# A change to a kernel

A Trainium2 kernel in raw Bass. Each change is traced through the code before it is run; then its result is given, and at the end why.

## The inputs

From the reference program:

~~~python
kernel_name = 'mk_adaln_d1_jaxref_r8_1b7f66'
_drawn_inputs = setup_inputs
def setup_inputs(seed: int=0):
    np.random.seed(seed)
    _w = jnp.asarray
    def _L0_attn_setup():
        import jax, jax.numpy as jnp
        import numpy as np
        B, T, C = (2, 256, 128)
        DIM, H = (128, 16)
        HD = DIM // H
        key = jax.random.key(seed)
        ks = jax.random.split(key, 6)
        s_in = 1.0 / np.sqrt(C)
        s_proj = 1.0 / np.sqrt(DIM)
        return {'x': jax.random.normal(ks[0], (B, T, C), dtype=jnp.float32), 'Wqkv': jax.random.normal(ks[1], (C, 3 * DIM), dtype=jnp.float32) * s_in, 'bqkv': jnp.zeros((3 * DIM,), dtype=jnp.float32), 'r_sigma': jnp.float32(0.1), 'Wproj': jax.random.normal(ks[2], (DIM, C), dtype=jnp.float32) * s_proj, 'bproj': jnp.zeros((C,), dtype=jnp.float32)}
    _L0_attn_in = _L0_attn_setup()
    def _L0_ffn_setup():
        import jax, jax.numpy as jnp
        import numpy as np
        B, T, D_IN, D_OUT = (4, 256, 128, 128)
        N_EXPERTS, N_ACTIVE = (8, 2)
        key = jax.random.key(seed)
        k1, k2, k3, k4, k5 = jax.random.split(key, 5)
        s_in = 1.0 / np.sqrt(D_IN)
        x = jax.random.normal(k1, (B, T, D_IN), dtype=jnp.float32)
        w_router = jax.random.uniform(k2, (N_EXPERTS, D_IN), jnp.float32, -s_in, s_in)
        b_router = jax.random.uniform(k3, (N_EXPERTS,), jnp.float32, -s_in, s_in)
        w_experts = jax.random.uniform(k4, (N_EXPERTS, D_OUT, D_IN), jnp.float32, -s_in, s_in)
        b_experts = jax.random.uniform(k5, (N_EXPERTS, D_OUT), jnp.float32, -s_in, s_in)
        return {'x': x, 'w_router': w_router, 'b_router': b_router, 'w_experts': w_experts, 'b_experts': b_experts}
    _L0_ffn_in = _L0_ffn_setup()
    _L0_c = _w((lambda *s: np.random.randn(*s).astype(np.float32) * 0.05)(16, 128))
    _L0_wmod = _w((lambda *s: np.random.randn(*s).astype(np.float32) * 0.05)(128, 6 * 128) * 128 ** (-0.5))
    _d = {'L0_attn_x': _L0_attn_in['x'], 'L0_attn_Wqkv': _L0_attn_in['Wqkv'], 'L0_attn_bqkv': _L0_attn_in['bqkv'], 'L0_attn_r_sigma': _L0_attn_in['r_sigma'], 'L0_attn_Wproj': _L0_attn_in['Wproj'], 'L0_attn_bproj': _L0_attn_in['bproj'], 'L0_ffn_w_router': _L0_ffn_in['w_router'], 'L0_ffn_b_router': _L0_ffn_in['b_router'], 'L0_ffn_w_experts': _L0_ffn_in['w_experts'], 'L0_ffn_b_experts': _L0_ffn_in['b_experts'], 'L0_c': _L0_c, 'L0_wmod': _L0_wmod}
    _x0 = _d['L0_attn_x']
    _d['L0_attn_x'] = jax.random.normal(jax.random.fold_in(jax.random.key(seed), 1), (16, 256, 128), dtype=_x0.dtype)
    del _x0
    return _d
def setup_inputs(seed=0):
    import zlib
    import numpy as np
    out = dict(_drawn_inputs(seed))
    spreads = {'L0_attn_bqkv': (0.0, 0.1), 'L0_attn_bproj': (0.0, 0.614)}
    factors = {'L0_ffn_b_experts': 8.0}
    for name, (base, spread) in spreads.items():
        noise = np.random.default_rng([zlib.crc32(name.encode()), seed]).standard_normal(out[name].shape)
        drawn = base * np.exp(spread * noise) if base else spread * noise
        out[name] = jnp.asarray(drawn.astype(out[name].dtype))
    for name, factor in factors.items():
        out[name] = (out[name] * factor).astype(out[name].dtype)
    return out
~~~

## The kernel

This version passes the check below. Parts that the changes do not touch are left out, as marked.

~~~python
from contextlib import ExitStack
import concourse.bass as bass
from concourse import mybir
F32 = mybir.dt.float32
F32R = mybir.dt.float32r
U32 = mybir.dt.uint32
ALU = mybir.AluOpType
ACT = mybir.ActivationFunctionType
AX = mybir.AxisListType
LN_EPS = 1e-5
GATE_MIN = 0.25
def adaln_block(nc, x, w_qkv, b_qkv, sigma, w_proj, b_proj, w_router, b_router, w_experts, b_experts, cond, w_mod, out):
    NB, T, C = x.shape
    P = 128
    NT = T // P
    NE = w_router.shape[0]
    HD = 8
    H = C // HD
    R = 4
    G = H // R
    ROWS = P // R
    VH = 40
    NC = 4
    EC = NE // NC
    STEPS = NE * NT
    HE = NE // 2
    WIDE = NB - 3
    NQKV = 3 * C
    NN = 2 * R * 2 * G
    xv = x.rearrange("b (p t) c -> b p (t c)", t=NT)
    ov = out.rearrange("b (p t) c -> b p (t c)", t=NT)
    rb_dram = nc.dram_tensor("rb_rows", [NB, 3 * C], F32).ap()
    with ExitStack() as ctx:
        def sb(name, shape, dt=F32):
            return ctx.enter_context(nc.sbuf_tensor(name, shape, dt))
        def sem(name):
            return ctx.enter_context(nc.semaphore(name))
        scores = ctx.enter_context(nc.psum_tensor("scores", [P, R, NT * T], F32))
        att_ps = ctx.enter_context(nc.psum_tensor("att_ps", [P, 512], F32))
        ffn_ps = ctx.enter_context(nc.psum_tensor("ffn_ps", [P, 512], F32))
        mid_ps = ctx.enter_context(nc.psum_tensor("mid_ps", [P, 512], F32))
        qkv_ps = ctx.enter_context(nc.psum_tensor("qkv_ps", [P, 512], F32))
# ... lines 43 to 160 left out
        wet_sb = sem("wet_sb")
# ... lines 162 to 177 left out
        v_ok = sem("v_ok")
# ... lines 179 to 199 left out
        logit_ok = sem("logit_ok")
# ... lines 201 to 212 left out
        acc_step = sem("acc_step")
# ... lines 214 to 218 left out
        last_step = sem("last_step")
        last_ok = sem("last_ok")
        def has(b):
            return 0 <= b < NB
        def f_bank(b, c):
            if b <= NB - 4:
                return ((att_ps, qkv_ps, ffn_ps, att_ps) if b < NB - 4 else (qkv_ps, ffn_ps, qkv_ps, ffn_ps))[c][:, :]
            if b == NB - 3:
                return (qkv_ps, ffn_ps)[c % 2][:, :]
            if b == NB - 2:
                return (qkv_ps[:, :], scores[:, 0, :], scores[:, 1, :], scores[:, 3, :])[c]
            return (ffn_ps[:, :], att_ps[:, :], qkv_ps[:, :], scores[:, 1, :])[c]
        def x_bank(b):
            return qkv_ps[:, 0:T] if b < 2 else mid_ps[:, T:2 * T]
        def v_bank(b):
            return ffn_ps
        def p_bank(b):
            return mid_ps if b < NB - 1 else scores[:, 2, :]
        def b_bank(b):
            if b < WIDE:
                return mid_ps[:, T:T + NT * C]
            return mid_ps[:, 0:NT * C] if b < NB - 1 else scores[:, 2, 0:NT * C]
        def m_bank(b):
            return ffn_ps[0:2 * NE, 0:T] if b < WIDE else mid_ps[0:2 * NE, 0:T]
        def norm_tile(b):
            return (slice(0, NN), slice(0, T)) if b == 0 else (slice(0, P), slice(0, P))
        def stacked(b):
            return 16 * (7 * (b // 2 + 1) - (2 if b % 2 == 0 else 0))
        def steps(b, n):
            return STEPS * b + n - (STEPS // 2 if b == NB - 1 else 0)
        hl_f = hl[:, :, :].bitcast(F32)
# ... lines 250 to 253 left out
        def _(sp):
# ... lines 255 to 267 left out
            def stack(b):
                par = b % 2
                done = st_in[par]
                if b < 2:
                    sp.wait_ge(st_ok[b], 2)
                else:
                    sp.wait_ge(qk_a, G * (b - 1))
                    sp.wait_ge(qk_b, G * (b - 1))
                sp.wait_ge(hi_ok, b + 1)
                sp.dma_start(st_f[0:P:4, par, :, :], hl_f[:, 0:4:2, :]).then_inc(done, 16)
                sp.wait_ge(lo_ok, b + 1)
                sp.dma_start(st_f[1:P:4, par, :, :], hl_f[:, 0:4:3, :]).then_inc(done, 16)
                if b > 0:
                    sp.dma_start(st_f[2:P:4, par, :, :], hl_f[:, 1:3, :]).then_inc(done, 16)
                sp.wait_ge(norm_ok, b + 1)
                if b == 0:
                    sp.dma_start(st_f[11:P:16, par, :, T:2 * T], np_f[NN // 2:NN, :]).then_inc(done, 16)
                else:
                    for t in range(NT):
                        sp.dma_start(st_f[3:P:16, par, :, t * P:(t + 1) * P], np_f[2 * t * ROWS:(2 * t + 1) * ROWS, 0:P]).then_inc(done, 16)
                        sp.dma_start(st_f[11:P:16, par, :, T + t * P:T + (t + 1) * P],
                                     np_f[(2 * t + 1) * ROWS:(2 * t + 2) * ROWS, 0:P]).then_inc(done, 16)
            def rows(b):
                sp.dma_start(rb_all[:, b, :], rb_dram[b].partition_broadcast(P)).then_inc(ld_rb[b % 2], 16)
            def step(k):
                if k >= 0 and has(k + 4):
                    sp.dma_start(x_all[:, k + 4, :], xv[k + 4]).then_inc(ld_xb[k % 2], 16)
                if k <= 1:
                    stack(k + 1)
                    if k >= 0:
                        rows(k + 1)
                if k >= 1 and has(k + 2):
                    stack(k + 2)
                    rows(k + 2)
                if k == -1:
                    sp.dma_start(x_all[:, 2:4, :], xv[2:4].rearrange("b p n -> p b n")).then_inc(ld_x1, 16)
                    sp.wait_ge(gates_ok, 2)
                    sp.dma_start(rb_dram, rb16[:, :]).then_inc(st_rb, 16)
                    sp.wait_ge(st_rb, 16)
                    sp.dma_start(rb_all[:, 0, :], rb_dram[0].partition_broadcast(P)).then_inc(ld_rb[0], 16)
                if has(k - 4):
                    if k - 4 == NB - 1:
                        sp.wait_ge(last_ok, 1)
                    else:
                        sp.wait_ge(res_ok, k - 3)
                    sp.dma_start(ov[k - 4], x_all[:, k - 4, :]).then_inc(stored, 16)
# ... lines 314 to 317 left out
        def _(pool):
# ... lines 319 to 328 left out
            def preset(par, half):
                nc.gpsimd.tensor_copy(st[:, par, :, half * T:(half + 1) * T],
                                      ones_col[:, half:half + 1].unsqueeze(1).broadcast_to([P, G, T])).then_inc(st_ok[par], 1)
            def rsqrt(n, b, par, bn, ve_ok, rstd_ok):
                pool.wait_ge(bn, b + 1)
                nc.gpsimd.tensor_tensor(ve[:, n, :], stats[:, n, par, 2:6:3], eps[:, :], ALU.add).then_inc(ve_ok, 1)
                pool.wait_ge(ve_ok, b + 1)
                nc.gpsimd.tensor_tensor(rstd[:, n, :], ve[:, n, :], expo[:, :], ALU.pow).then_inc(rstd_ok, 1)
# ... lines 337 to 342 left out
            def gate(b):
                par = b % 2
                wide = gated[:, par, :].rearrange("p (t c) -> p t c", t=NT)
                pool.wait_ge(acc_step, STEPS * (b + 1))
                if b < WIDE:
                    nc.gpsimd.tensor_tensor(wide, acc[:, par, 0, :, :], acc[:, par, 1, :, :], ALU.add).then_inc(both_ok, 1)
                    pool.wait_ge(both_ok, b + 1)
                    pool.wait_ge(bias_in, b + 1)
                    nc.gpsimd.tensor_tensor(gated[:, par, :], gated[:, par, :], bias_sb[:, :], ALU.add).then_inc(bias_out, 1)
                    pool.wait_ge(bias_out, b + 1)
                nc.gpsimd.tensor_tensor(wide, wide if b < WIDE else acc[:, par, 0, :, :],
                                        rb_all[:, b, 2 * C:3 * C].unsqueeze(1).broadcast_to([P, NT, C]), ALU.mult).then_inc(gated_ok, 1)
                pool.wait_ge(gated_ok, b + 1)
                nc.gpsimd.tensor_tensor(x_all[:, b, :], x_all[:, b, :], gated[:, par, :], ALU.add).then_inc(res_ok, 1)
            def weigh(k):
                par = k % 2
                pool.wait_ge(ld_rb[par], 16 * (k // 2 + 1))
                if k == 0:
                    pool.wait_ge(ld_proj, 16)
                else:
                    pool.wait_ge(proj_ps, k)
                nc.gpsimd.tensor_tensor(wg[:, :], wproj_sb[:, :], rb_all[:, k, 0:C], ALU.mult).then_inc(wg_ok, 1)
                xs = x_all[:, k, :].rearrange("p (t c) -> p t c", t=NT)
                nc.gpsimd.tensor_tensor(xs, xs, rb_all[:, k, C:2 * C].unsqueeze(1).broadcast_to([P, NT, C]), ALU.add).then_inc(xp_ok, 1)
            def first_norm(b):
                rsqrt(0, b, b % 2, bn1, ve1, rstd1)
                normalise(b, b % 2)
            def parts(b):
                pool.wait_ge(qkf_ok, b + 1)
                nc.gpsimd.tensor_tensor(sq[:, :, :], qkf[:, :, :], qkf[:, :, :], ALU.mult).then_inc(sq_ok, 1)
                pool.wait_ge(hi_ok, b + 1)
                nc.gpsimd.tensor_tensor(hl[:, 1:4:2, :], qkf[:, :, :], hl_f[:, 0:4:2, :], ALU.subtract).then_inc(lo_ok, 1)
            def step(k):
                if k == -2:
                    rsqrt(0, 0, 0, bn1, ve1, rstd1)
                    return
                if k == -1:
                    first_norm(1)
                    pool.wait_ge(norm_ok, 1)
                    preset(1, 0)
                    preset(1, 1)
                    nc.gpsimd.memset(vpad[:, 1, :, :, :].rearrange("p t h w -> p (t h w)"), 0.0).then_inc(vpad1_ok, 1)
                    return
                if k <= 1:
                    parts(k + 1)
                if has(k + 2):
                    first_norm(k + 2)
                if k == 0:
                    weigh(k)
                if has(k - 4):
                    gate(k - 4)
                if k > 0 and has(k + 2):
                    parts(k + 2)
                if k > 0:
                    weigh(k)
                if has(k - 1):
                    rsqrt(1, k - 1, (k + 1) % 2, bn2, ve2, rstd2)
            def tail():
                b = NB - 1
                rsqrt(1, b, b % 2, bn2, ve2, rstd2)
                pool.wait_ge(x2n_ok, NB)
                gate(b - 3)
                gate(b - 2)
                pool.wait_ge(h2_hi_ok, NB)
                nc.gpsimd.tensor_tensor(h2_lo[:, b % 2, :], h2[:, :], h2_hi[:, b % 2, :].bitcast(F32), ALU.subtract).then_inc(h2_parts, 1)
                q = (b - 1) % 2
                wide = gated[:, q, :].rearrange("p (t c) -> p t c", t=NT)
                for e in range(1, NE // 2):
                    pool.wait_ge(prod_ok, e + 1)
                    if e > 1:
                        pool.wait_ge(sum_ok, e - 1)
                    nc.gpsimd.tensor_tensor(wide, wide if e > 1 else prod[:, 0, :, :], prod[:, e, :, :], ALU.add).then_inc(sum_ok, 1)
                pool.wait_ge(acc_step, steps(b, 0))
                pool.wait_ge(sum_ok, NE // 2 - 1)
                nc.gpsimd.tensor_tensor(wide, wide, acc[:, q, 0, :, :], ALU.add).then_inc(sum_ok, 1)
                pool.wait_ge(sum_ok, NE // 2)
                nc.gpsimd.tensor_tensor(wide, wide, rb_all[:, b - 1, 2 * C:3 * C].unsqueeze(1).broadcast_to([P, NT, C]), ALU.mult).then_inc(gated_ok, 1)
                pool.wait_ge(gated_ok, b)
                nc.gpsimd.tensor_tensor(x_all[:, b - 1, :], x_all[:, b - 1, :], gated[:, q, :], ALU.add).then_inc(res_ok, 1)
# ... lines 422 to 426 left out
        def _(act):
# ... lines 428 to 431 left out
            act.wait_ge(ct_ps, 1)
            nc.scalar.activation(silu_t[:, 0, :], ffn_ps[:, 0:NB], ACT.Exp, scale=-1.0).then_inc(c_exp, 1)
            def preset():
                act.wait_ge(cols_ok, 1)
                nc.scalar.copy(st[:, 0, :, T:2 * T], ones_col[:, 1:2].unsqueeze(1).broadcast_to([P, G, T])).then_inc(st_ok[0], 1)
# ... lines 437 to 442 left out
            def high_parts():
                act.wait_ge(qkf_ok, 1)
                nc.scalar.copy(hl[:, 0:4:2, :], qkf[:, :, :]).then_inc(hi_ok, 1)
            def norm_high(b):
                act.wait_ge(n_ps, b + 1)
                nc.scalar.copy(norm_hi[norm_tile(b)], qkv_ps[norm_tile(b)]).then_inc(nh_ok, 1)
# ... lines 449 to 455 left out
            def exp(k, g, half):
                n = G * k + g
                act.wait_ge((qk_a, qk_b)[half], n + 1)
                if k > 0:
                    act.wait_ge(pv_done, n - G + 1)
                nc.scalar.activation(probs[:, g, 2 * half:2 * half + 2, :], scores[:, 2 * half:2 * half + 2, :], ACT.Exp,
                                     scale=two_sigma).then_inc((exp_a, exp_b)[half], 1)
# ... lines 463 to 467 left out
            def heads_out(b):
                act.wait_ge(pv_done, G * (b + 1))
                nc.scalar.copy(o_sb[:, :], att_ps[:, 0:T]).then_inc(o_ok, 1)
            def second_norm(b):
                act.wait_ge(x2t_ps, b + 1)
                if b > 0:
                    act.wait_ge(h2_parts, b)
                nc.scalar.activation(h2[:, :], mid_ps[:, 0:T], ACT.Identity, bias=shift_col[:, 1, b:b + 1],
                                     scale=scale_col[:, 1, b:b + 1]).then_inc(h2_ok, 1)
            def mask_rows(b):
                act.wait_ge(m_ps, b + 1)
                nc.scalar.copy(mask_t[:, :], mid_ps[0:2 * NE, 0:T]).then_inc(m_sb, 1)
            def keep_bias(b):
                act.wait_ge(b_ps, b + 1)
                if b > 0:
                    act.wait_ge(bias_out, b)
                nc.scalar.copy(bias_sb[:, :], b_bank(b)).then_inc(bias_in, 1)
            def first_norm(b):
                act.wait_ge(xt_ps, b + 1)
                if b == 0:
                    act.wait_ge(mod_sb, 2)
                nc.scalar.activation(h1[:, b % 2, :], x_bank(b), ACT.Identity, bias=shift_col[:, 0, b:b + 1],
                                     scale=scale_col[:, 0, b:b + 1]).then_inc(h1_ok, 1)
            def step(k):
                if k == -1:
                    high_parts()
                    act.wait_ge(ld_sig, 16)
                    nc.scalar.mul(sig[:, 1:2], sig[:, 0:1], 2.0).then_inc(sig_ok, 1)
                    first_low_rows()
                    first_norm_rows()
                    act.wait_ge(sig_ok, 1)
                    nc.scalar.reg_load(two_sigma, sig[0:1, 1:2].bitcast(U32))
                    act.wait_ge(ld_be, 32)
                    nc.scalar.copy(be_hi[:, :], be_sb[:, :]).then_inc(be_hi_ok, 1)
                if k < 0:
                    first_norm(k + 2)
                    return
                exp(k, 0, 0)
                exp(k, 0, 1)
                if has(k - 1):
                    heads_out(k - 1)
                if k > 1:
                    norm_high(k + 1)
                exp(k, 1, 0)
                exp(k, 1, 1)
                if k <= 1:
                    norm_high(k + 1)
                if has(k - 4):
                    keep_bias(k - 4)
                if k > 0 and has(k + 2):
                    first_norm(k + 2)
                if has(k - 2):
                    second_norm(k - 2)
                exp(k, 2, 0)
                exp(k, 2, 1)
                exp(k, 3, 0)
                exp(k, 3, 1)
                if k == 0:
                    first_norm(k + 2)
                if k == NB - 2:
                    keep_bias(k - 3)
                    second_norm(k - 1)
            def last():
                b = NB - 1
                exp(b, 0, 0)
                exp(b, 0, 1)
                heads_out(b - 1)
                exp(b, 1, 0)
                exp(b, 1, 1)
                mask_rows(b - 2)
                exp(b, 2, 0)
                start_acc(b - 2)
                exp(b, 2, 1)
                second_norm(b - 1)
                exp(b, 3, 0)
                exp(b, 3, 1)
# ... lines 544 to 551 left out
            def tail():
                b = NB - 1
                mask_rows(b - 1)
                heads_out(b)
                start_acc(b - 1)
                products(b - 1, 0)
                second_norm(b)
                act.wait_ge(h2_ok, NB)
                nc.scalar.copy(h2_hi[:, b % 2, :], h2[:, :]).then_inc(h2_hi_ok, 1)
                products(b - 1, 1)
                mask_rows(b)
                products(b, 2)
                products(b, 3)
# ... lines 565 to 571 left out
        def _(dve):
# ... lines 573 to 643 left out
            def experts(b, c):
                q = b % 2
                bank = f_bank(b, c)
                dve.wait_ge(f_ps, NC * b + c + 1)
                if b < WIDE:
                    h, t = c // NT, c % NT
                    if c == 0 and b >= 2:
                        dve.wait_ge(both_ok, b - 1)
                    for e in range(HE):
                        j = HE * c + e
                        y = bank[:, e * C:(e + 1) * C]
                        m = mask[:, q, t, 0, HE * h + e:HE * h + e + 1].bitcast(F32)
                        a = acc[:, q, e % 2, t, :]
                        if h == 0 and e < 2:
                            v.tensor_scalar(a, y, m, None, ALU.mult).then_inc(acc_step, 1)
                        else:
                            dve.wait_ge(acc_step, STEPS * b + j - 1)
                            v.scalar_tensor_tensor(a, y, m, a, ALU.mult, ALU.add).then_inc(acc_step, 1)
                    return
                for e in range(EC):
                    for t in range(NT):
                        j = NT * (EC * (c if b != NB - 2 else c - NC // 2) + e) + t
                        y = bank[:, (t * EC + e) * C:(t * EC + e + 1) * C]
                        m = mask[:, q, t, 0, EC * c + e:EC * c + e + 1].bitcast(F32)
                        if j < NT and b == NB - 1:
                            dve.wait_ge(gated_ok, b - 1)
                            dve.wait_ge(mask_ok, b + 1)
                            v.tensor_scalar(acc[:, q, 0, t, :], y, m, None, ALU.mult).then_inc(acc_step, 1)
                            continue
                        if j < NT:
                            dve.wait_ge(acc_init, b - WIDE + 1)
                        else:
                            dve.wait_ge(acc_step, steps(b, j - NT + 1))
                        v.scalar_tensor_tensor(acc[:, q, 0, t, :], y, m, acc[:, q, 0, t, :], ALU.mult, ALU.add).then_inc(acc_step, 1)
            def queries_keys(b):
                dve.wait_ge(qk_ps, b + 1)
                if b >= 2:
                    dve.wait_ge(lo_ok, b)
                if b == 0:
                    dve.wait_ge(bqk_ok, 1)
                v.tensor_tensor(qkf[:, :, :], qkv_ps[:, :].rearrange("p (a n) -> p a n", a=2),
                                bqk_col[:, :].unsqueeze(2).broadcast_to([P, 2, T]), ALU.add).then_inc(qkf_ok, 1)
            def high_parts(b):
                dve.wait_ge(st_in[(b - 1) % 2], stacked(b - 1))
                v.tensor_tensor(hl[:, 0:4:2, :], qkv_ps[:, :].rearrange("p (a n) -> p a n", a=2),
                                bqk_col[:, :].unsqueeze(2).broadcast_to([P, 2, T]), ALU.add).then_inc(hi_ok, 1)
            def norm_rows(b):
                dve.wait_ge(n_ps, b + 1)
                if b == 0:
                    v.tensor_copy(norm_hi[norm_tile(b)], qkv_ps[norm_tile(b)]).then_inc(nh_ok, 1)
                dve.wait_ge(nh_ok, b + 1)
                if b == 0:
                    dve.wait_ge(nw_ok, 3)
                tile = norm_tile(b)
                v.scalar_tensor_tensor(norm_parts[tile], norm_hi[tile].bitcast(F32), lo_col[tile[0], :], qkv_ps[tile],
                                       ALU.mult, ALU.add).then_inc(norm_ok, 1)
            def values(b):
                dve.wait_ge(v_ps, b + 1)
                if b == 1:
                    dve.wait_ge(vpad1_ok, 1)
                v.tensor_tensor(vpad[:, b % 2, :, :, 0:HD],
                                v_bank(b)[:, 0:NT * C].rearrange("p (t h d) -> p t h d", t=NT, d=HD),
                                bq_all[:, 2 * C:3 * C].rearrange("p (h d) -> p h d", d=HD).unsqueeze(1).broadcast_to([P, NT, H, HD]),
                                ALU.add).then_inc(v_ok, 1)
            def first_residual(b):
                dve.wait_ge(proj_ps, b + 1)
                dve.wait_ge(xp_ok, b + 1)
                v.tensor_tensor(x_all[:, b, :], p_bank(b)[:, 0:NT * C], x_all[:, b, :], ALU.add).then_inc(x1_ok, 1)
            def second_stats(b):
                dve.wait_ge(x1_ok, b + 1)
                ln_stats(1, b, b % 2, bn2)
# ... lines 715 to 721 left out
            def mask_rows(b):
                dve.wait_ge(m_ps, b + 1)
                v.tensor_copy(mask_t[:, :], m_bank(b)).then_inc(m_sb, 1)
            def keep_bias(b):
                dve.wait_ge(b_ps, b + 1)
                dve.wait_ge(bias_out, b)
                v.tensor_copy(bias_sb[:, :], b_bank(b)).then_inc(bias_in, 1)
# ... lines 729 to 734 left out
            def take_logits(b):
                dve.wait_ge(r_ps, b + 1)
                if b == 0:
                    dve.wait_ge(ld_br, 16)
                    dve.wait_ge(slot_ok, 1)
                v.tensor_tensor(logit[:, :, :], mid_ps[:, 0:NT * NE].rearrange("p (t e) -> p t e", t=NT),
                                br_all[:, :].unsqueeze(1).broadcast_to([P, NT, NE]), ALU.add).then_inc(logit_ok, 1)
            def choose(b):
                dve.wait_ge(logit_ok, b + 1)
                for t in range(NT):
                    i = v.max(top[:, t, :], logit[:, t, :])
# ... lines 746 to 754 left out
                v.tensor_tensor(mask[:, b % 2, :, :, :], eq[:, :, 0:1, :].broadcast_to([P, NT, 2, NE]),
                                eq[:, :, 1:2, :].broadcast_to([P, NT, 2, NE]), ALU.add).then_inc(mask_ok, 1)
            def split_weights():
                dve.wait_ge(wet_sb, 1)
                v.tensor_copy(we_hi[:, :], we_t[:, :]).then_inc(we_hi_ok, 1)
                dve.wait_ge(we_hi_ok, 1)
                v.tensor_tensor(we_lo[:, :], we_t[:, :], we_hi[:, :].bitcast(F32), ALU.subtract).then_inc(we_ok, 1)
            def first_stats(b):
                if b <= 2:
                    dve.wait_ge((ld_x, ld_x0, ld_x1)[b], 16)
                elif b >= 4:
                    dve.wait_ge(ld_xb[b % 2], 16 * (b // 2 - 1))
                ln_stats(0, b, b % 2, bn1)
            def step(k):
                if k == -2:
                    first_stats(0)
                    silu()
                    first_normalise()
                    modulation(0)
                    return
                if k == -1:
                    first_stats(1)
                    bias_columns()
                    queries_keys(0)
                    first_parts()
                    norm_rows(0)
                    values(0)
                    modulation(1)
                    gate_rows()
                    expert_weights(0)
                    queries_keys(1)
                    high_parts(1)
                    expert_weights(1)
                    return
                if k == 0:
                    first_stats(2)
                if k == 1:
                    queries_keys(2)
                    high_parts(2)
                if has(k + 1):
                    norm_rows(k + 1)
                if has(k - 3):
                    mask_rows(k - 3)
                    experts(k - 3, 0)
                    experts(k - 3, 1)
                    experts(k - 3, 2)
                if has(k - 2):
                    take_logits(k - 2)
                if has(k - 3):
                    experts(k - 3, 3)
                if k > 0 and has(k + 2):
                    queries_keys(k + 2)
                    high_parts(k + 2)
                if has(k - 1):
                    first_residual(k - 1)
                    second_stats(k - 1)
                if has(k - 2):
                    choose(k - 2)
                if has(k + 1):
                    values(k + 1)
                if has(k + 3):
                    first_stats(k + 3)
                if has(k - 2):
                    split_h2(k - 2)
                if has(k - 1):
                    normalise(k - 1)
                if k == 0:
                    split_weights()
                if k == NB - 2:
                    mask_rows(k - 2)
                    experts(k - 2, 0)
            def last():
                b = NB - 1
                experts(b - 3, 1)
                take_logits(b - 2)
                choose(b - 2)
                experts(b - 3, 2)
                first_residual(b - 1)
                keep_bias(b - 3)
                second_stats(b - 1)
                split_h2(b - 2)
                normalise(b - 1)
                experts(b - 3, 3)
                experts(b - 2, 0)
                take_logits(b - 1)
                choose(b - 1)
                split_h2(b - 1)
                experts(b - 2, 1)
                experts(b - 2, 2)
            def tail():
                b = NB - 1
                first_residual(b)
                second_stats(b)
                experts(b - 2, 3)
                normalise(b)
                experts(b - 1, 2)
                take_logits(b)
                choose(b)
                experts(b - 1, 3)
                experts(b, 0)
                experts(b, 1)
                par = b % 2
                dve.wait_ge(last_ps, 1)
                dve.wait_ge(acc_step, steps(b, STEPS // 2))
                wide = acc[:, par, 0, :, :].rearrange("p t c -> p (t c)")
                v.tensor_tensor(wide, wide, b_bank(b), ALU.add).then_inc(last_step, 1)
                dve.wait_ge(last_step, 1)
                v.tensor_tensor(acc[:, par, 0, :, :], acc[:, par, 0, :, :], rb_all[:, b, 2 * C:3 * C].unsqueeze(1).broadcast_to([P, NT, C]),
                                ALU.mult).then_inc(last_step, 1)
                dve.wait_ge(last_step, 2)
                v.tensor_tensor(x_all[:, b, :], x_all[:, b, :], wide, ALU.add).then_inc(last_ok, 1)
# ... lines 866 to 873 left out
        def _(pe):
            def warm_up(n, w=P, bank=None):
                for _ in range(n):
                    pe.matmul(scores[:, R - 1, 0:w] if bank is None else bank[:, 0:w], ident[:, :], ident[:, 0:w], start=True, stop=True)
# ... lines 878 to 898 left out
            def expert_weights():
                pe.wait_ge(ld_we, 16)
                pe.wait_ge(ld_wr, 16)
                pe.wait_ge(mod2_sb, 2)
                pe.wait_ge(v_ok, 1)
                for e in range(NE):
                    pe.transpose((ffn_ps, mid_ps)[e // 4][:, (e % 4) * C:(e % 4 + 1) * C], we_sb[:, e, :], ident[:, :])
                pe.transpose(att_ps[:, 2 * C:2 * C + NE], wr_sb[:, :], ident[0:NE, 0:NE]).then_inc(wet_ps, 1)
            def qk_scores(k, g):
                n = G * k + g
                par = k % 2
                if g == 0:
                    pe.wait_ge(st_in[par], stacked(k))
                if n > 0:
                    pe.wait_ge(exp_a, n)
                else:
                    pe.wait_ge(g_step, 4)
                for t in range(NT):
                    for r in range(R):
                        rows = slice(r * ROWS, (r + 1) * ROWS)
                        if t == 0 and r == 2 and n > 0:
                            pe.wait_ge(exp_b, n)
                        i = pe.matmul(scores[:, r, t * T:(t + 1) * T], st[rows, par, g, t * P:(t + 1) * P],
                                      st[rows, par, g, T:2 * T], start=True, stop=True)
                        if t == NT - 1 and r % 2 == 1:
                            i.then_inc((qk_a, qk_b)[r // 2], 1)
            def pv(b, g, halves=range(NT)):
                if 0 in halves:
                    pe.wait_ge(exp_a, G * b + g + 1)
                    pe.wait_ge(exp_b, G * b + g + 1)
                    if g == 0:
                        pe.wait_ge(v_ok, b + 1)
                        if b > 0:
                            pe.wait_ge(o_ok, b)
                            if 3 <= b < NB - 1:
                                pe.wait_ge(acc_step, STEPS * (b - 2))
                        else:
                            pe.wait_ge(wr_sb_ok, 1)
                for t in halves:
                    for r in range(R):
                        heads = vpad[:, b % 2, t, r * G:(r + 1) * G, :].rearrange("p h w -> p (h w)")
                        i = pe.matmul(att_ps[r * ROWS:(r + 1) * ROWS, 0:T], heads[:, g * ROWS:(g + 1) * ROWS],
                                      probs[:, g, r, t * T:(t + 1) * T], start=(g == 0 and t == 0), stop=(g == G - 1 and t == NT - 1))
                if NT - 1 in halves:
                    i.then_inc(pv_done, 1)
            def strips(n=R):
                return [slice(j * (P // n), (j + 1) * (P // n)) for j in range(n)]
            def qk_rows(b):
                pe.wait_ge(h1_ok, b + 1)
                if b >= 5:
                    pe.wait_ge(acc_step, STEPS * (b - 5) + 2 * HE)
                elif b >= 2:
                    pe.wait_ge(norm_ok, b)
                if b == 0:
                    pe.wait_ge(wqk_ok, 1)
                for a in range(2):
                    for m in strips():
                        i = pe.matmul(qkv_ps[m, a * T:(a + 1) * T], wqk_sb[:, a, m], h1[:, b % 2, :], start=True, stop=True)
                i.then_inc(qk_ps, 1)
            def values(b):
                if b == 1:
                    pe.wait_ge(wet_sb, 1)
                elif b >= 4:
                    pe.wait_ge(acc_step, STEPS * (b - 4) + 3 * HE)
                elif b > 1:
                    pe.wait_ge(v_ok, b)
                for t in range(NT):
                    tokens = h1[:, b % 2, t * P:(t + 1) * P]
                    for m in strips():
                        i = pe.matmul(v_bank(b)[m, t * C:(t + 1) * C], tokens[:, m], wqkv_sb[:, 2 * C:3 * C], start=True, stop=True)
                i.then_inc(v_ps, 1)
            def norms(b):
                pe.wait_ge(sq_ok, b + 1)
                if b == 0:
                    pe.wait_ge(nw_ok, 3)
                else:
                    pe.wait_ge(hi_ok, b + 1)
                rows, tokens = norm_tile(b)
                n = tokens.stop
                for j in range(rows.stop // ROWS):
                    a, t = j % 2, j // 2
                    i = pe.matmul(qkv_ps[j * ROWS:(j + 1) * ROWS, tokens], nw[:, :, :, :].rearrange("p r i g -> p (r i g)"),
                                  sq[:, a, t * n:(t + 1) * n], start=True, stop=True)
                i.then_inc(n_ps, 1)
            def turn_x(b):
                pe.wait_ge(xn_ok, b + 1)
                if b == 1:
                    pe.wait_ge(v_ok, b)
                    pe.wait_ge(norm_ok, b)
                if b == 2:
                    pe.wait_ge(wet_sb, 1)
                if b > 3:
                    pe.wait_ge(x1_ok, b - 3)
                if b > 4:
                    pe.wait_ge(logit_ok, b - 4)
                if b > 5:
                    pe.wait_ge(bias_in, b - 5)
                for t in range(NT):
                    i = pe.transpose(x_bank(b)[:, t * P:(t + 1) * P], xn[:, b % 2, t * C:(t + 1) * C], ident[:, :])
                i.then_inc(xt_ps, 1)
            def project(b):
                pe.wait_ge(o_ok, b + 1)
                pe.wait_ge(wg_ok, b + 1)
                if b == 0:
                    pe.wait_ge(wet_sb, 1)
                elif b < NB - 1:
                    pe.wait_ge(logit_ok, b)
                for t in range(NT):
                    tokens = o_sb[:, t * P:(t + 1) * P]
                    for m in strips():
                        i = pe.matmul(p_bank(b)[m, t * C:(t + 1) * C], tokens[:, m], wg[:, :], start=True, stop=True)
                i.then_inc(proj_ps, 1)
            def turn_x2(b):
                pe.wait_ge(x2n_ok, b + 1)
                if b > 0:
                    pe.wait_ge(logit_ok, b)
                if 2 <= b < WIDE + 2:
                    pe.wait_ge(bias_in, b - 1)
                if b > WIDE:
                    pe.wait_ge(acc_init, b - WIDE)
                for t in range(NT):
                    i = pe.transpose(mid_ps[:, t * P:(t + 1) * P], x2n[:, b % 2, t * C:(t + 1) * C], ident[:, :])
                i.then_inc(x2t_ps, 1)
            def router(b):
                pe.wait_ge(h2_ok, b + 1)
                if b < WIDE:
                    pe.wait_ge(h1_ok, min(b + 5, NB))
                for t in range(NT):
                    tokens = h2[:, t * P:(t + 1) * P]
                    for m in strips(R if b < NB - 1 else 1):
                        i = pe.matmul(mid_ps[m, t * NE:(t + 1) * NE], tokens[:, m], wr_t[:, :], start=True, stop=True)
                i.then_inc(r_ps, 1)
            def turn_mask(b):
                if b == 0:
                    pe.wait_ge(ident_r_ok, 1)
                pe.wait_ge(mask_ok, b + 1)
                if b < WIDE:
                    pe.wait_ge(v_ok, b + 4)
                elif b < NB - 2:
                    pe.wait_ge(x1_ok, b + 2)
                    pe.wait_ge(bias_in, b)
                for t in range(NT):
                    i = pe.transpose(m_bank(b)[:, t * P:(t + 1) * P].bitcast(F32R),
                                     mask[:, b % 2, t, :, :].rearrange("p a e -> p (a e)"), ident_r[:, :])
                i.then_inc(m_ps, 1)
            def expert_bias(b):
                pe.wait_ge(m_sb, b + 1)
                if b < WIDE:
                    pe.wait_ge(logit_ok, b + 2)
                    pe.wait_ge(x1_ok, min(b + 3, NB - 2))
                    if b == WIDE - 1:
                        pe.wait_ge(h2_ok, b + 2)
                if b == 0:
                    pe.wait_ge(be_ok, 1)
                for t in range(NT):
                    i = pe.matmul(b_bank(b)[:, t * C:(t + 1) * C], mask_t[:, t * P:(t + 1) * P], be_parts[:, :],
                                  start=b < NB - 1 or t == 0, stop=b < NB - 1)
                if b < NB - 1:
                    i.then_inc(b_ps, 1)
# ... lines 1058 to 1063 left out
            def experts(b, c):
                if c == 0:
                    pe.wait_ge(h2_parts, b + 1)
                    if b == 0:
                        pe.wait_ge(we_ok, 1)
                if b < NB - 4 and c == 0:
                    pe.wait_ge(o_ok, b + 3)
                elif b < NB - 4 and c == 1:
                    pe.wait_ge(norm_ok, b + 5)
                elif b < NB - 4 and c == 2:
                    pe.wait_ge(m_sb, b + 1)
                elif b < NB - 4:
                    pe.wait_ge(acc_step, steps(b, HE))
                elif b == NB - 4 and c == 0:
                    pe.wait_ge(norm_ok, NB)
                elif b == NB - 4 and c == 1:
                    pe.wait_ge(m_sb, b + 1)
                elif b <= NB - 3:
                    pe.wait_ge(acc_step, steps(b, (c - 1) * EC * NT))
                elif b == NB - 2 and c == 0:
                    pe.wait_ge(acc_step, steps(b - 1, 3 * EC * NT))
                elif b == NB - 1 and c == 3:
                    pe.wait_ge(acc_step, steps(b - 1, EC * NT))
                for t in (c % NT,) if b < WIDE else range(NT):
                    dst = f_bank(b, c) if b < WIDE else f_bank(b, c)[:, t * EC * C:(t + 1) * EC * C]
                    hi, lo = h2_hi[:, b % 2, t * P:(t + 1) * P], h2_lo[:, b % 2, t * P:(t + 1) * P]
                    es = slice(c // NT * HE * C, (c // NT + 1) * HE * C) if b < WIDE else slice(c * EC * C, (c + 1) * EC * C)
                    pe.matmul(dst, hi, we_hi[:, es], start=True, stop=False)
                    pe.matmul(dst, lo, we_hi[:, es], start=False, stop=False)
                    i = pe.matmul(dst, hi, we_lo[:, es], start=False, stop=True)
                i.then_inc(f_ps, 1)
            def last_experts(part):
                b = NB - 1
                if part == 0:
                    pe.wait_ge(h2_hi_ok, b + 1)
                    pe.wait_ge(acc_step, steps(b - 1, 0))
                    pe.wait_ge(prod_ok, EC)
                else:
# ... lines 1102 to 1123 left out
            def step(k):
                if k == -1:
                    start()
                    return
                if k == -2:
                    turn_x(0)
                    warm_up(2)
                    return
                qk_scores(k, 0)
                if k <= 1:
                    qk_rows(k + 1)
                if has(k - 1):
                    pv(k - 1, 2)
                    pv(k - 1, 3)
                if k > 1:
                    norms(k + 1)
                qk_scores(k, 1)
                if k <= 1:
                    norms(k + 1)
                if has(k - 4):
                    expert_bias(k - 4)
                if has(k - 3):
                    turn_mask(k - 3)
                    experts(k - 3, 0)
                    experts(k - 3, 1)
                    experts(k - 3, 2)
                if has(k - 2):
                    turn_x2(k - 2)
                if k > 0 and has(k + 2):
                    turn_x(k + 2)
                if has(k - 3):
                    experts(k - 3, 3)
                qk_scores(k, 2)
                if k > 0 and has(k + 2):
                    qk_rows(k + 2)
                if has(k - 2):
                    router(k - 2)
                values(k + 1)
                if has(k - 1):
                    project(k - 1)
                qk_scores(k, 3)
                pv(k, 0)
                pv(k, 1)
                if k == 0:
                    turn_x(k + 2)
                if k == NB - 2:
                    expert_bias(k - 3)
                    turn_mask(k - 2)
                    experts(k - 2, 0)
                    turn_x2(k - 1)
                    experts(k - 2, 1)
            def last():
                b = NB - 1
                qk_scores(b, 0)
                pv(b - 1, 2)
                router(b - 2)
                pv(b - 1, 3)
                experts(b - 3, 2)
                qk_scores(b, 1)
                expert_bias(b - 3)
                project(b - 1)
                experts(b - 3, 3)
                turn_mask(b - 2)
                qk_scores(b, 2)
                pv(b, 0)
                expert_bias(b - 2)
                experts(b - 2, 0)
                turn_x2(b - 1)
                pv(b, 1)
                qk_scores(b, 3)
                router(b - 1)
                pv(b, 2)
                experts(b - 2, 1)
                experts(b - 2, 2)
                turn_mask(b - 1)
            def tail():
                b = NB - 1
                pv(b, 3)
                expert_bias(b - 1)
                project(b)
                experts(b - 2, 3)
                experts(b - 1, 0)
                experts(b - 1, 1)
                experts(b - 1, 2)
                turn_x2(b)
                experts(b - 1, 3)
                router(b)
                last_experts(0)
                last_experts(1)
                turn_mask(b)
                experts(b, 3)
                expert_bias(b)
                last_sum()
# ... lines 1217 to 1221 left out
_INS = ['L0_attn_x', 'L0_attn_Wqkv', 'L0_attn_bqkv', 'L0_attn_r_sigma', 'L0_attn_Wproj', 'L0_attn_bproj',
        'L0_ffn_w_router', 'L0_ffn_b_router', 'L0_ffn_w_experts', 'L0_ffn_b_experts', 'L0_c', 'L0_wmod']
def kernel(**inputs):
# ... lines 1225 to 1230 left out
    for name in _INS:
# ... lines 1232 to 1235 left out
        args.append(nc.dram_tensor(f"in_{name}_dram", a.shape, _mybir.dt.from_np(a.dtype), kind="ExternalInput").ap())
    shape = inputs['L0_attn_x'].shape
    args.append(nc.dram_tensor("out_dram", shape, _mybir.dt.float32, kind="ExternalOutput").ap())
# ... lines 1239 to 1242 left out
~~~

## The check

Each version is built for the chip and then run in the instruction-level simulator with its race detector on. The run must end, and the outputs must be finite and agree with the reference within bounds. A version can fail by a data race, a semaphore race, a deadlock, NaN or inf, wrong values, a read of memory that it has not written, or a refusal by the build. The simulator fills memory that was never written with NaN and refuses most reads of bytes that still belong to an earlier tile. The race detector takes semaphore waits and drains, with what follows from them, as order. Queue order serves between TensorE's matmuls and transposes, except in the row-tile case below; on another engine it does not order a compute instruction's write after an earlier compute instruction's read, whatever the distance. It also counts as data races, when nothing orders them, two engines on one PSUM bank and 32-partition quadrant, reads included; two matmuls from different row tiles of one tiling mode into one bank and quadrant; and two Pool instructions in which different Q7 cores both read or both write the same 16 partitions, the cores being counted from each operand's start partition. A wait on an engine's compute instruction covers its earlier compute instructions. Most reads of SBUF or PSUM bytes last written under another tensor's name are refused, padding included.

## Change 1, to the kernel above

~~~diff
--- before.py
+++ after.py
@@ -222,7 +222,7 @@
             return 0 <= b < NB
         def f_bank(b, c):
             if b <= NB - 4:
-                return ((att_ps, qkv_ps, ffn_ps, att_ps) if b < NB - 4 else (qkv_ps, ffn_ps, qkv_ps, ffn_ps))[c][:, :]
+                return ((att_ps, qkv_ps, ffn_ps, ffn_ps) if b < NB - 4 else (qkv_ps, ffn_ps, qkv_ps, ffn_ps))[c][:, :]
             if b == NB - 3:
                 return (qkv_ps, ffn_ps)[c % 2][:, :]
             if b == NB - 2:
@@ -231,7 +231,7 @@
         def x_bank(b):
             return qkv_ps[:, 0:T] if b < 2 else mid_ps[:, T:2 * T]
         def v_bank(b):
-            return ffn_ps
+            return mid_ps[:, T:T + NT * C] if b > 0 else ffn_ps[:, 0:NT * C]
         def p_bank(b):
             return mid_ps if b < NB - 1 else scores[:, 2, :]
         def b_bank(b):
@@ -292,11 +292,11 @@
             def step(k):
                 if k >= 0 and has(k + 4):
                     sp.dma_start(x_all[:, k + 4, :], xv[k + 4]).then_inc(ld_xb[k % 2], 16)
-                if k <= 1:
+                if k <= 0:
                     stack(k + 1)
-                    if k >= 0:
+                    if k == 0:
                         rows(k + 1)
-                if k >= 1 and has(k + 2):
+                if k >= 0 and has(k + 2):
                     stack(k + 2)
                     rows(k + 2)
                 if k == -1:
@@ -383,20 +383,20 @@
                     preset(1, 1)
                     nc.gpsimd.memset(vpad[:, 1, :, :, :].rearrange("p t h w -> p (t h w)"), 0.0).then_inc(vpad1_ok, 1)
                     return
-                if k <= 1:
-                    parts(k + 1)
-                if has(k + 2):
-                    first_norm(k + 2)
                 if k == 0:
-                    weigh(k)
+                    parts(1)
+                    first_norm(2)
+                    weigh(0)
                 if has(k - 4):
                     gate(k - 4)
-                if k > 0 and has(k + 2):
+                if has(k + 2):
                     parts(k + 2)
                 if k > 0:
                     weigh(k)
                 if has(k - 1):
                     rsqrt(1, k - 1, (k + 1) % 2, bn2, ve2, rstd2)
+                if has(k + 3):
+                    first_norm(k + 3)
             def tail():
                 b = NB - 1
                 rsqrt(1, b, b % 2, bn2, ve2, rstd2)
@@ -506,11 +506,11 @@
                 exp(k, 0, 1)
                 if has(k - 1):
                     heads_out(k - 1)
-                if k > 1:
+                if k > 0:
                     norm_high(k + 1)
                 exp(k, 1, 0)
                 exp(k, 1, 1)
-                if k <= 1:
+                if k == 0:
                     norm_high(k + 1)
                 if has(k - 4):
                     keep_bias(k - 4)
@@ -520,10 +520,10 @@
                     second_norm(k - 2)
                 exp(k, 2, 0)
                 exp(k, 2, 1)
+                if k == 0:
+                    first_norm(k + 2)
                 exp(k, 3, 0)
                 exp(k, 3, 1)
-                if k == 0:
-                    first_norm(k + 2)
                 if k == NB - 2:
                     keep_bias(k - 3)
                     second_norm(k - 1)
@@ -702,7 +702,7 @@
                 if b == 1:
                     dve.wait_ge(vpad1_ok, 1)
                 v.tensor_tensor(vpad[:, b % 2, :, :, 0:HD],
-                                v_bank(b)[:, 0:NT * C].rearrange("p (t h d) -> p t h d", t=NT, d=HD),
+                                v_bank(b).rearrange("p (t h d) -> p t h d", t=NT, d=HD),
                                 bq_all[:, 2 * C:3 * C].rearrange("p (h d) -> p h d", d=HD).unsqueeze(1).broadcast_to([P, NT, H, HD]),
                                 ALU.add).then_inc(v_ok, 1)
             def first_residual(b):
@@ -788,9 +788,8 @@
                     return
                 if k == 0:
                     first_stats(2)
-                if k == 1:
-                    queries_keys(2)
-                    high_parts(2)
+                if has(k - 4):
+                    experts(k - 4, 3)
                 if has(k + 1):
                     norm_rows(k + 1)
                 if has(k - 3):
@@ -800,9 +799,11 @@
                     experts(k - 3, 2)
                 if has(k - 2):
                     take_logits(k - 2)
-                if has(k - 3):
-                    experts(k - 3, 3)
-                if k > 0 and has(k + 2):
+                if k == 0:
+                    values(1)
+                    first_stats(3)
+                    split_weights()
+                if has(k + 2):
                     queries_keys(k + 2)
                     high_parts(k + 2)
                 if has(k - 1):
@@ -810,17 +811,16 @@
                     second_stats(k - 1)
                 if has(k - 2):
                     choose(k - 2)
-                if has(k + 1):
+                if k > 0:
                     values(k + 1)
-                if has(k + 3):
+                if k > 0 and has(k + 3):
                     first_stats(k + 3)
                 if has(k - 2):
                     split_h2(k - 2)
                 if has(k - 1):
                     normalise(k - 1)
-                if k == 0:
-                    split_weights()
                 if k == NB - 2:
+                    experts(k - 3, 3)
                     mask_rows(k - 2)
                     experts(k - 2, 0)
             def last():
@@ -931,7 +931,7 @@
                         if b > 0:
                             pe.wait_ge(o_ok, b)
                             if 3 <= b < NB - 1:
-                                pe.wait_ge(acc_step, STEPS * (b - 2))
+                                pe.wait_ge(acc_step, STEPS * (b - 3) + HE)
                         else:
                             pe.wait_ge(wr_sb_ok, 1)
                 for t in halves:
@@ -958,10 +958,8 @@
             def values(b):
                 if b == 1:
                     pe.wait_ge(wet_sb, 1)
-                elif b >= 4:
-                    pe.wait_ge(acc_step, STEPS * (b - 4) + 3 * HE)
-                elif b > 1:
-                    pe.wait_ge(v_ok, b)
+                if b >= 3:
+                    pe.wait_ge(logit_ok, b - 2)
                 for t in range(NT):
                     tokens = h1[:, b % 2, t * P:(t + 1) * P]
                     for m in strips():
@@ -985,8 +983,8 @@
                 if b == 1:
                     pe.wait_ge(v_ok, b)
                     pe.wait_ge(norm_ok, b)
-                if b == 2:
-                    pe.wait_ge(wet_sb, 1)
+                if b >= 2:
+                    pe.wait_ge(v_ok, max(b - 1, 2))
                 if b > 3:
                     pe.wait_ge(x1_ok, b - 3)
                 if b > 4:
@@ -1012,6 +1010,8 @@
                 pe.wait_ge(x2n_ok, b + 1)
                 if b > 0:
                     pe.wait_ge(logit_ok, b)
+                if b < WIDE:
+                    pe.wait_ge(v_ok, b + 3)
                 if 2 <= b < WIDE + 2:
                     pe.wait_ge(bias_in, b - 1)
                 if b > WIDE:
@@ -1033,7 +1033,8 @@
                     pe.wait_ge(ident_r_ok, 1)
                 pe.wait_ge(mask_ok, b + 1)
                 if b < WIDE:
-                    pe.wait_ge(v_ok, b + 4)
+                    if b > 0:
+                        pe.wait_ge(acc_step, STEPS * b)
                 elif b < NB - 2:
                     pe.wait_ge(x1_ok, b + 2)
                     pe.wait_ge(bias_in, b)
@@ -1046,6 +1047,7 @@
                 if b < WIDE:
                     pe.wait_ge(logit_ok, b + 2)
                     pe.wait_ge(x1_ok, min(b + 3, NB - 2))
+                    pe.wait_ge(v_ok, min(b + 5, NB))
                     if b == WIDE - 1:
                         pe.wait_ge(h2_ok, b + 2)
                 if b == 0:
@@ -1073,7 +1075,7 @@
                 elif b < NB - 4 and c == 2:
                     pe.wait_ge(m_sb, b + 1)
                 elif b < NB - 4:
-                    pe.wait_ge(acc_step, steps(b, HE))
+                    pe.wait_ge(acc_step, steps(b, 3 * HE))
                 elif b == NB - 4 and c == 0:
                     pe.wait_ge(norm_ok, NB)
                 elif b == NB - 4 and c == 1:
@@ -1130,15 +1132,15 @@
                     warm_up(2)
                     return
                 qk_scores(k, 0)
-                if k <= 1:
+                if k == 0:
                     qk_rows(k + 1)
                 if has(k - 1):
                     pv(k - 1, 2)
                     pv(k - 1, 3)
-                if k > 1:
+                if k > 0:
                     norms(k + 1)
                 qk_scores(k, 1)
-                if k <= 1:
+                if k == 0:
                     norms(k + 1)
                 if has(k - 4):
                     expert_bias(k - 4)
@@ -1151,8 +1153,6 @@
                     turn_x2(k - 2)
                 if k > 0 and has(k + 2):
                     turn_x(k + 2)
-                if has(k - 3):
-                    experts(k - 3, 3)
                 qk_scores(k, 2)
                 if k > 0 and has(k + 2):
                     qk_rows(k + 2)
@@ -1161,11 +1161,16 @@
                 values(k + 1)
                 if has(k - 1):
                     project(k - 1)
+                if k == 0:
+                    turn_x(k + 2)
+                pv(k, 0, (0,))
                 qk_scores(k, 3)
-                pv(k, 0)
+                pv(k, 0, (1,))
                 pv(k, 1)
                 if k == 0:
-                    turn_x(k + 2)
+                    qk_rows(k + 2)
+                if has(k - 3):
+                    experts(k - 3, 3)
                 if k == NB - 2:
                     expert_bias(k - 3)
                     turn_mask(k - 2)
~~~

### Trace

1. Hunks in order.
- `f_bank`: for b<12, c=3 moves from `att_ps` to `ffn_ps`.
- `v_bank`: b>0 moves from `ffn_ps` to `mid_ps[:, T:2T]`, now returned already sliced.
- SP: `stack(2)`, `rows(2)` move from step 1 to step 0.
- Pool: `first_norm(k+3)` closes each step; `parts(2)` is in step 0.
- ACT: `norm_high(2)` moves before `exp(1,1)`; `first_norm(2)` before `exp(0,3)`.
- DVE `values` drops a slice. DVE `step`: `experts(k-4,3)` heads step k; step 0 is reordered; `experts(11,3)` is added in step 14.
- PE waits change in `pv`, `values`, `turn_x`, `turn_x2`, `turn_mask`, `expert_bias`, `experts` c=3.
- PE `step`: `pv(k,0)` is split around `qk_scores(k,3)`; `experts(k-3,3)` goes last; `turn_x(2)`, `qk_rows(2)` move.

Constants: NB=16, STEPS=16, HE=4, WIDE=13, G=4.

2. Shapes. `mid_ps[:, 256:512]` is 256 columns; PE indexes `[m, t*C:(t+1)*C]` inside it, and the DVE rearrange gives 2×16×8. Legal for both engines.

3. Bank `ffn_ps`. From `turn_mask(0)` on, its users for b<12 are `turn_mask(b)`, c=2 and c=3. Does the mask transpose meet the previous c=3 read? `pe.wait_ge(acc_step, STEPS * b)` needs all 16 steps of b-1, the last being `experts(b-1,3)`, at the top of DVE step k. c=2 waits `m_sb` b+1, after the mask copy. c=3 waits 16b+12, all of c=2. For b=0, the earlier user was the expert weights; PE `values(1)` still waits `wet_sb` first. For b=12, `turn_mask` waits 192, met by `experts(11,3)` at the end of DVE step 14, before `mask_rows(12)`; PE issues `experts(11,3)` before `turn_mask(12)`. `f_ps` order agrees on both engines throughout.

4. Bank `att_ps`. c=0 of b=k-3 waits `o_ok` k, so `heads_out(k-1)` has read. `pv(k,0)` waits `STEPS*(b-3)+HE`: at k=3 that is 4, at k=14 it is 180, exactly the c=0 reads of batches 0 and 11. At b=15 there is no such wait, but batch 12 does not use `att_ps`. This bank closes.

5. Bank `mid_ps`, middle step. PE writes in order: `expert_bias(k-4)`, `turn_x2(k-2)`, `turn_x(k+2)`, `router(k-2)`, `values(k+1)`, `project(k-1)`.
- `expert_bias` waits `v_ok` k+1, so `values(k)` has been read; earlier DVE reads are covered by that wait.
- `turn_x2` waits `bias_in` k-3, so ACT has read the bias.
- `router` waits `h1_ok` k+3 and `h2_ok` k-1: both ACT reads are over.
- `values(k+1)` waits `logit_ok` k-1, the logits of k-2.

Does `project(k-1)` write while DVE reads `values(k+1)` in the same bank? PE issues them back to back. On DVE, `first_residual(k-1)` comes first and waits `proj_ps` k, so the values read starts only after the projection. No overlap.

6. `mid_ps`, first trips. k=0: `values(1)` waits `wet_sb`; `turn_x(2)` waits `v_ok` 2; `qk_rows(2)` waits `h1_ok` 3, which orders `first_norm(2)` before step 1. k=1: `turn_x(3)`, then `qk_rows(3)` waits `h1_ok` 4, then `values(2)`, whose missing `v_ok` wait is supplied by `turn_x(2)`. `project(0)` precedes the DVE values read as in step 5. k=2: `turn_x2(0)` waits `v_ok` 3. k=3: `turn_x2(1)` waits `v_ok` 4. Last trip k=14: `turn_x2(12)` waits 15, `values(15)` waits `logit_ok` 13, `expert_bias(11)` waits `v_ok` 16, all met by earlier DVE work. `turn_x2(13)` has no `v_ok` wait but follows `expert_bias(11)` on PE.

7. Bank `qkv_ps`. `norms(k+1)` waits `hi_ok` k+2; c=1 waits `norm_ok` k+2; `qk_rows(k+2)` waits 16(k-3)+8, or `norm_ok` b for b of 2 to 4. `norm_rows` waits `nh_ok`, keeping ACT and DVE reads apart. `experts(12,0)` waits `norm_ok` 16.

8. Step 0 deadlock check. DVE: `norm_rows(1)` needs `norms(1)` and `norm_high(1)`, after `qk_scores(0,1)` and `exp(0,1)`. `values(1)` needs PE `values(1)`. ACT `first_norm(2)` needs `turn_x(2)`, which PE issues before `qk_scores(0,3)` and which waits `v_ok` 2 and `xn_ok` 3 (Pool after `first_stats(2)`). DVE `queries_keys(2)` needs `qk_rows(2)` and `lo_ok` 2 from `parts(1)`. `high_parts(2)` needs `st_in[1]` at 112, the seven transfers of `stack(1)`, after `norm_rows(1)`. Every arrow points back.

9. Later deadlock. Pool `first_norm(k+2)` at the end of step k-1 waits `first_stats(k+2)` in DVE step k-1, and `turn_x(k+2)` consumes it in PE step k. `gate(k-4)` precedes `parts(k+2)`, as before; it needs `experts(k-4,3)` and the bias, neither needing `parts(k+2)`. `gate(11)` needs a Pool step 15; that loop is left out and not altered.

10. Semaphore race on `ld_rb`. Can `rows(k+2)` increment before `weigh(k)` has seen `rows(k)`? For k=0, `rows(2)` follows `norm_ok` 3, which needs `parts(2)`, behind `weigh(0)` on Pool. For k>0, `rows(k+2)` follows `norm_rows(k+2)` in DVE step k+1, behind the DVE `normalise(k-1)` of step k. If that normalise waits `rstd2`, as `rsqrt(1,k-1)` increments it after `weigh(k)`, the order holds; its body is left out, and Pool's relative order of those two is unchanged. `ld_xb[0]`: the load of 6 follows `norm_ok` 4, after `first_stats(4)`.

11. Reused buffers under the late c=3.
- `mask[(k-4)%2]`: `choose(k-2)` waits `logit_ok` k-1, whose increment follows `experts(k-4,3)` on DVE.
- `h2_hi`, `h2_lo` slots: `split_h2(k-2)` comes after DVE waited `f_ps` for `experts(k-4,3)`, so PE has read them.
- `sq`: `parts(k+2)` waits `qkf_ok` from `qk_rows(k+2)`, issued after `norms(k+1)`; k=0 included.
- `norm_hi`: `norm_high(2)` depends on `sq_ok` 3, after `norm_rows(1)`.
- `xn`: `first_norm(k+3)` follows `parts(k+2)`, which implies `turn_x(k+1)` is over.
- `stats`: `first_stats(k+3)` follows `norm_rows(k+1)`, which implies `parts(k+1)`, behind `rsqrt(0,k+1)`.
- `vpad`: `pv(k-1,3)` precedes PE `values(k+1)`.

12. Split `pv(k,0)`. Half 0 waits and opens the four quadrants with `start`; half 1 adds with `start=False` and increments `pv_done` once. `qk_scores(k,3)` writes only `scores`, so the bits in `att_ps` survive. The Trainium skill's PSUM page says `first_mm` clears only its own bank and quadrants.

13. Weighing. No fault follows from the printed lines. The riskiest new access is the DVE `values(k+1)` read in `mid_ps` beside `project(k-1)`, closed by `first_residual`'s wait on `proj_ps`. What remains is the unseen bodies (`normalise`, `start`, `expert_weights`). The forecast is a pass.

Verdict before the run: it passes the check (chance of passing: 83 in 100).

### Result

The version passed the check.

## Why change 1 passed

A near version deadlocked:

~~~text
DeadlockException: Deadlock detected!
simulate(): machine quiescent with 20 timeline(s) still parked — deadlock:
  core 0 I-1461: parked on SemWait { wait: SyncWait { sync_type: semaphore, id: 162, ant_name: Some("qk_ps"), wait_mode: sem_ge_imm, wait_value: Some(3), wait_reg: None }, receive_overhead_ns: 11 }
  core 0 I-2678: parked on SemWait { wait: SyncWait { sync_type: semaphore, id: 171, ant_name: Some("v_ok"), wait_mode: sem_ge_imm, wait_value: Some(2), wait_reg: None }, receive_overhead_ns: 29 }
[cut]
~~~

From that version to this one:

~~~diff
--- before.py
+++ after.py
@@ -800,4 +800,8 @@
                 if has(k - 2):
                     take_logits(k - 2)
+                if k == 0:
+                    values(1)
+                    first_stats(3)
+                    split_weights()
                 if has(k + 2):
                     queries_keys(k + 2)
@@ -808,7 +812,7 @@
                 if has(k - 2):
                     choose(k - 2)
-                if has(k + 1):
+                if k > 0:
                     values(k + 1)
-                if has(k + 3):
+                if k > 0 and has(k + 3):
                     first_stats(k + 3)
                 if has(k - 2):
@@ -816,6 +820,4 @@
                 if has(k - 1):
                     normalise(k - 1)
-                if k == 0:
-                    split_weights()
                 if k == NB - 2:
                     experts(k - 3, 3)
@@ -983,5 +985,5 @@
                     pe.wait_ge(norm_ok, b)
                 if b >= 2:
-                    pe.wait_ge(v_ok, b)
+                    pe.wait_ge(v_ok, max(b - 1, 2))
                 if b > 3:
                     pe.wait_ge(x1_ok, b - 3)
@@ -1009,4 +1011,6 @@
                 if b > 0:
                     pe.wait_ge(logit_ok, b)
+                if b < WIDE:
+                    pe.wait_ge(v_ok, b + 3)
                 if 2 <= b < WIDE + 2:
                     pe.wait_ge(bias_in, b - 1)
~~~

The change could most easily have broken at step 0, where `turn_x(2)` gained a wait on `v_ok`. It needs 2, the increment of DVE `values(1)`. PE issues `qk_rows(2)`, which gives `qk_ps` 3, only after `turn_x(2)`. DVE runs its queue in order, so `values(1)` must stand before `queries_keys(2)`; the block `if k == 0:` with `values(1)` puts it there.

In the near version `values(k + 1)` came after `queries_keys(k + 2)`. DVE stopped on `qk_ps` >= 3 and PE on `v_ok` >= 2: the message's I-1461 and I-2678. It prints no engine names, but those semaphores and values fit this pair. The rule comes from the code and the message: two in-order queues must not each wait on an increment queued behind the other's wait.

A second fault stood behind it (not run). The near `pe.wait_ge(v_ok, b)` at b=3 needs `values(2)`, whose matmuls PE issues after `turn_x(3)` in step 1. `max(b - 1, 2)` asks for 2 there and k+1 in each step k from 1 on, which `values(k)` has already given.

On a chip. No chip run of this version is shown, and a pass in the simulator leaves that open.

The trace in hindsight. Step 8 decided it: it lists `values(1)` before `queries_keys(2)` and has `turn_x(2)` wait on `v_ok` 2, whose `values(1)` matmuls PE has already issued. It did not name that DVE order as the fragile point; step 13 named the `mid_ps` read beside `project(k-1)` instead, which step 5 closes soundly. Step 10 rested on the left-out `normalise` and step 9 on a left-out Pool loop; the pass settles both for the simulator.

To carry over. When a matmul result moves to another PSUM bank and its old readers become new waits on TensorE, check for each wait that the awaited VectorE instruction stands ahead of any VectorE wait on what TensorE issues later, first trips included.
